# Expert stage: the reshuffle of the activated rows through DRAM moved from the Sync queue to the Scalar queue, with one scratch buffer, one completion semaphore and reordered Scalar and Vector steps

A Trainium2 kernel in raw Bass, reviewed for correctness before it was run.

## The reference

~~~python
import numpy as np
import jax
import jax.numpy as jnp
def _softmax(x, axis=-1):
    return jax.nn.softmax(x, axis=axis)
def _gelu(x):
    return jax.nn.gelu(x, approximate=True)
def _silu(x):
    return jax.nn.silu(x)
def _sigmoid(x):
    return jax.nn.sigmoid(x)
def _layernorm(x, axis=-1, eps=1e-05):
    m = jnp.mean(x, axis=axis, keepdims=True)
    v = jnp.var(x, axis=axis, keepdims=True)
    return (x - m) / jnp.sqrt(v + eps)
def _scatter_add(tgt, idx, src, axis=0):
    return tgt.at[idx].add(src)
def _segment_sum(src, seg, n):
    return jax.ops.segment_sum(src, seg, n)
kernel_name = 'mk_prb_d1_jaxref_r2_1b945c'
def setup_inputs(seed: int=0):
    np.random.seed(seed)
    _w = jnp.asarray
    def _L0_attn_setup():
        import jax, jax.numpy as jnp
        import numpy as np
        D_STATE = 16
        DT_RANK = 6
        EPS = 1e-05
        def layer_norm(x, w, b):
            mu = jnp.mean(x, axis=-1, keepdims=True)
            var = jnp.mean((x - mu) ** 2, axis=-1, keepdims=True)
            return (x - mu) * jax.lax.rsqrt(var + EPS) * w + b
        def selective_scan(u, delta, A, Bp, Cp, Dp):
            delta_A = jnp.exp(jnp.einsum('bld,dn->bldn', delta, A))
            delta_B_u = jnp.einsum('bld,bln,bld->bldn', delta, Bp, u)
            Bsz, L, D = u.shape
            def step(x, inp):
                dA_t, dBu_t, C_t = inp
                x = dA_t * x + dBu_t
                y = jnp.einsum('bdn,bn->bd', x, C_t)
                return (x, y)
            x0 = jnp.zeros((Bsz, D, D_STATE), dtype=u.dtype)
            xs = (jnp.swapaxes(delta_A, 0, 1), jnp.swapaxes(delta_B_u, 0, 1), jnp.swapaxes(Cp, 0, 1))
            _, ys = jax.lax.scan(step, x0, xs)
            y = jnp.swapaxes(ys, 0, 1)
            return y + u * Dp
        def ssm(x, x_proj_W, dt_proj_W, dt_proj_b, A_log, D_param):
            A = -jnp.exp(A_log.astype(jnp.float32))
            dbc = x @ x_proj_W.T
            delta_r = dbc[..., :DT_RANK]
            Bp = dbc[..., DT_RANK:DT_RANK + D_STATE]
            Cp = dbc[..., DT_RANK + D_STATE:]
            delta = jax.nn.softplus(delta_r @ dt_proj_W.T + dt_proj_b) * 0.001
            return selective_scan(x, delta, A, Bp, Cp, D_param.astype(jnp.float32))
        key = jax.random.key(seed)
        ks = jax.random.split(key, 10)
        B, L, C, Din = (16, 1024, 1024, 96)
        A = jnp.tile(jnp.arange(1, D_STATE + 1, dtype=jnp.float32)[None, :], (Din, 1))
        return {'feat_patch': jax.random.normal(ks[0], (B, L, C), dtype=jnp.float32), 'ln_w': jnp.ones((C,), jnp.float32), 'ln_b': jnp.zeros((C,), jnp.float32), 'in_proj_W': jax.random.normal(ks[1], (Din, C), jnp.float32) * (1.0 / np.sqrt(C)), 'conv_w': jax.random.normal(ks[2], (Din, 1, 3), jnp.float32) * 0.3, 'conv_b': jnp.zeros((Din,), jnp.float32), 'x_proj_W': jax.random.normal(ks[3], (DT_RANK + 2 * D_STATE, Din), jnp.float32) * (1.0 / np.sqrt(Din)), 'dt_proj_W': jax.random.normal(ks[4], (Din, DT_RANK), jnp.float32) * (1.0 / np.sqrt(DT_RANK)), 'dt_proj_b': jnp.zeros((Din,), jnp.float32), 'A_log': jnp.log(A), 'D_param': jnp.ones((Din,), jnp.float32), 'out_proj_W': jax.random.normal(ks[5], (C, Din), jnp.float32) * (1.0 / np.sqrt(Din))}
    _L0_attn_in = _L0_attn_setup()
    def _L0_ffn_setup():
        import jax, jax.numpy as jnp
        import numpy as np
        B, S, H = (2, 1024, 1024)
        E, G, TKG, K = (32, 8, 4, 8)
        I, SI = (512, 1024)
        ROUTED_SCALE = 2.5
        def _moe_forward(hidden_states, router_w, router_bias, w_gate, w_up, w_down, sw_gate, sw_up, sw_down):
            x = hidden_states.reshape(-1, H)
            T = x.shape[0]
            logits = x.astype(jnp.float32) @ router_w.astype(jnp.float32)
            scores = jax.nn.sigmoid(logits)
            scores_grouped = (scores + router_bias).reshape(T, G, E // G)
            top2, _ = jax.lax.top_k(scores_grouped, 2)
            group_scores = top2.sum(-1)
            _, top_groups = jax.lax.top_k(group_scores, TKG)
            mask = jnp.ones((T, G), bool).at[jnp.arange(T)[:, None], top_groups].set(False)
            masked = jnp.where(mask[:, :, None], 0.0, scores_grouped).reshape(T, E)
            _, top_k_index = jax.lax.top_k(masked, K)
            tkw = jnp.take_along_axis(scores, top_k_index, axis=-1)
            tkw = tkw / tkw.sum(-1, keepdims=True)
            tkw = (tkw * ROUTED_SCALE).astype(hidden_states.dtype)
            flat_idx = top_k_index.reshape(-1)
            sort_idx = jnp.argsort(flat_idx)
            xs = jnp.repeat(x, K, axis=0)[sort_idx]
            group_sizes = jnp.bincount(flat_idx, length=E).astype(jnp.int32)
            gate = jax.lax.ragged_dot(xs, w_gate, group_sizes)
            up = jax.lax.ragged_dot(xs, w_up, group_sizes)
            down = jax.lax.ragged_dot(jax.nn.silu(gate) * up, w_down, group_sizes)
            unsort = jnp.argsort(sort_idx)
            routed = (down[unsort].reshape(T, K, H) * tkw[..., None]).sum(axis=1)
            shared = jax.nn.silu(x @ sw_gate) * (x @ sw_up) @ sw_down
            return (routed + shared).reshape(hidden_states.shape)
        key = jax.random.key(seed)
        ks = jax.random.split(key, 9)
        def w(k, shape, fan_in):
            return jax.random.normal(k, shape, jnp.float32) / np.float32(np.sqrt(fan_in))
        return dict(hidden_states=jax.random.normal(ks[0], (B, S, H), jnp.float32), router_w=w(ks[1], (H, E), H), router_bias=jnp.zeros((E,), jnp.float32), w_gate=w(ks[2], (E, H, I), H), w_up=w(ks[3], (E, H, I), H), w_down=w(ks[4], (E, I, H), I), sw_gate=w(ks[5], (H, SI), H), sw_up=w(ks[6], (H, SI), H), sw_down=w(ks[7], (SI, H), SI))
    _L0_ffn_in = _L0_ffn_setup()
    _d = {'L0_attn_feat_patch': _L0_attn_in['feat_patch'], 'L0_attn_ln_w': _L0_attn_in['ln_w'], 'L0_attn_ln_b': _L0_attn_in['ln_b'], 'L0_attn_in_proj_W': _L0_attn_in['in_proj_W'], 'L0_attn_conv_w': _L0_attn_in['conv_w'], 'L0_attn_conv_b': _L0_attn_in['conv_b'], 'L0_attn_x_proj_W': _L0_attn_in['x_proj_W'], 'L0_attn_dt_proj_W': _L0_attn_in['dt_proj_W'], 'L0_attn_dt_proj_b': _L0_attn_in['dt_proj_b'], 'L0_attn_A_log': _L0_attn_in['A_log'], 'L0_attn_D_param': _L0_attn_in['D_param'], 'L0_attn_out_proj_W': _L0_attn_in['out_proj_W'], 'L0_ffn_router_w': _L0_ffn_in['router_w'], 'L0_ffn_router_bias': _L0_ffn_in['router_bias'], 'L0_ffn_w_gate': _L0_ffn_in['w_gate'], 'L0_ffn_w_up': _L0_ffn_in['w_up'], 'L0_ffn_w_down': _L0_ffn_in['w_down'], 'L0_ffn_sw_gate': _L0_ffn_in['sw_gate'], 'L0_ffn_sw_up': _L0_ffn_in['sw_up'], 'L0_ffn_sw_down': _L0_ffn_in['sw_down']}
    _x0 = _d['L0_attn_feat_patch']
    _d['L0_attn_feat_patch'] = jax.random.normal(jax.random.fold_in(jax.random.key(seed), 1), (2, 4096, 1024), dtype=_x0.dtype)
    del _x0
    return _d
def reference(L0_attn_feat_patch, L0_attn_ln_w, L0_attn_ln_b, L0_attn_in_proj_W, L0_attn_conv_w, L0_attn_conv_b, L0_attn_x_proj_W, L0_attn_dt_proj_W, L0_attn_dt_proj_b, L0_attn_A_log, L0_attn_D_param, L0_attn_out_proj_W, L0_ffn_router_w, L0_ffn_router_bias, L0_ffn_w_gate, L0_ffn_w_up, L0_ffn_w_down, L0_ffn_sw_gate, L0_ffn_sw_up, L0_ffn_sw_down):
    def _L0_attn_ref(feat_patch, ln_w, ln_b, in_proj_W, conv_w, conv_b, x_proj_W, dt_proj_W, dt_proj_b, A_log, D_param, out_proj_W):
        import jax, jax.numpy as jnp
        import numpy as np
        D_STATE = 16
        DT_RANK = 6
        EPS = 1e-05
        def layer_norm(x, w, b):
            mu = jnp.mean(x, axis=-1, keepdims=True)
            var = jnp.mean((x - mu) ** 2, axis=-1, keepdims=True)
            return (x - mu) * jax.lax.rsqrt(var + EPS) * w + b
        def selective_scan(u, delta, A, Bp, Cp, Dp):
            delta_A = jnp.exp(jnp.einsum('bld,dn->bldn', delta, A))
            delta_B_u = jnp.einsum('bld,bln,bld->bldn', delta, Bp, u)
            Bsz, L, D = u.shape
            def step(x, inp):
                dA_t, dBu_t, C_t = inp
                x = dA_t * x + dBu_t
                y = jnp.einsum('bdn,bn->bd', x, C_t)
                return (x, y)
            x0 = jnp.zeros((Bsz, D, D_STATE), dtype=u.dtype)
            xs = (jnp.swapaxes(delta_A, 0, 1), jnp.swapaxes(delta_B_u, 0, 1), jnp.swapaxes(Cp, 0, 1))
            _, ys = jax.lax.scan(step, x0, xs)
            y = jnp.swapaxes(ys, 0, 1)
            return y + u * Dp
        def ssm(x, x_proj_W, dt_proj_W, dt_proj_b, A_log, D_param):
            A = -jnp.exp(A_log.astype(jnp.float32))
            dbc = x @ x_proj_W.T
            delta_r = dbc[..., :DT_RANK]
            Bp = dbc[..., DT_RANK:DT_RANK + D_STATE]
            Cp = dbc[..., DT_RANK + D_STATE:]
            delta = jax.nn.softplus(delta_r @ dt_proj_W.T + dt_proj_b) * 0.001
            return selective_scan(x, delta, A, Bp, Cp, D_param.astype(jnp.float32))
        residual = feat_patch
        x = layer_norm(feat_patch, ln_w, ln_b)
        x = x @ in_proj_W.T
        x_ncl = jnp.swapaxes(x, 1, 2)
        x_ncl = jax.lax.conv_general_dilated(x_ncl, conv_w, window_strides=(1,), padding=((1, 1),), dimension_numbers=('NCH', 'OIH', 'NCH'), feature_group_count=96)
        x_ncl = x_ncl + conv_b[None, :, None]
        x = jnp.swapaxes(x_ncl, 1, 2)
        x = jax.nn.silu(x)
        y = ssm(x, x_proj_W, dt_proj_W, dt_proj_b, A_log, D_param)
        out = y @ out_proj_W.T
        return out + residual
    def _L0_ffn_ref(hidden_states, router_w, router_bias, w_gate, w_up, w_down, sw_gate, sw_up, sw_down):
        import jax, jax.numpy as jnp
        import numpy as np
        B, S, H = (2, 1024, 1024)
        E, G, TKG, K = (32, 8, 4, 8)
        I, SI = (512, 1024)
        ROUTED_SCALE = 2.5
        def _moe_forward(hidden_states, router_w, router_bias, w_gate, w_up, w_down, sw_gate, sw_up, sw_down):
            x = hidden_states.reshape(-1, H)
            T = x.shape[0]
            logits = x.astype(jnp.float32) @ router_w.astype(jnp.float32)
            scores = jax.nn.sigmoid(logits)
            scores_grouped = (scores + router_bias).reshape(T, G, E // G)
            top2, _ = jax.lax.top_k(scores_grouped, 2)
            group_scores = top2.sum(-1)
            _, top_groups = jax.lax.top_k(group_scores, TKG)
            mask = jnp.ones((T, G), bool).at[jnp.arange(T)[:, None], top_groups].set(False)
            masked = jnp.where(mask[:, :, None], 0.0, scores_grouped).reshape(T, E)
            _, top_k_index = jax.lax.top_k(masked, K)
            tkw = jnp.take_along_axis(scores, top_k_index, axis=-1)
            tkw = tkw / tkw.sum(-1, keepdims=True)
            tkw = (tkw * ROUTED_SCALE).astype(hidden_states.dtype)
            flat_idx = top_k_index.reshape(-1)
            sort_idx = jnp.argsort(flat_idx)
            xs = jnp.repeat(x, K, axis=0)[sort_idx]
            group_sizes = jnp.bincount(flat_idx, length=E).astype(jnp.int32)
            gate = jax.lax.ragged_dot(xs, w_gate, group_sizes)
            up = jax.lax.ragged_dot(xs, w_up, group_sizes)
            down = jax.lax.ragged_dot(jax.nn.silu(gate) * up, w_down, group_sizes)
            unsort = jnp.argsort(sort_idx)
            routed = (down[unsort].reshape(T, K, H) * tkw[..., None]).sum(axis=1)
            shared = jax.nn.silu(x @ sw_gate) * (x @ sw_up) @ sw_down
            return (routed + shared).reshape(hidden_states.shape)
        return _moe_forward(hidden_states, router_w, router_bias, w_gate, w_up, w_down, sw_gate, sw_up, sw_down)
    x = L0_attn_feat_patch
    xn = _layernorm(x, axis=-1)
    x = x + _L0_attn_ref(xn, L0_attn_ln_w, L0_attn_ln_b, L0_attn_in_proj_W, L0_attn_conv_w, L0_attn_conv_b, L0_attn_x_proj_W, L0_attn_dt_proj_W, L0_attn_dt_proj_b, L0_attn_A_log, L0_attn_D_param, L0_attn_out_proj_W) + _L0_ffn_ref(xn, L0_ffn_router_w, L0_ffn_router_bias, L0_ffn_w_gate, L0_ffn_w_up, L0_ffn_w_down, L0_ffn_sw_gate, L0_ffn_sw_up, L0_ffn_sw_down)
    return x
_drawn_inputs = setup_inputs
def setup_inputs(seed=0):
    import zlib
    import numpy as np
    out = dict(_drawn_inputs(seed))
    spreads = {'L0_attn_ln_w': (1.0, 0.2),
     'L0_attn_ln_b': (0.0, 0.524),
     'L0_attn_conv_b': (0.0, 0.1),
     'L0_attn_dt_proj_b': (0.0, 2.0),
     'L0_attn_D_param': (1.0, 0.6),
     'L0_ffn_router_bias': (0.0, 0.342)}
    factors = {'L0_attn_x_proj_W': 6.057, 'L0_attn_dt_proj_W': 8.0, 'L0_attn_A_log': 8.0}
    for name, (base, spread) in spreads.items():
        noise = np.random.default_rng([zlib.crc32(name.encode()), seed]).standard_normal(out[name].shape)
        drawn = base * np.exp(spread * noise) if base else spread * noise
        out[name] = jnp.asarray(drawn.astype(out[name].dtype))
    for name, factor in factors.items():
        out[name] = (out[name] * factor).astype(out[name].dtype)
    return out
~~~

## The kernel before

This version passed the check below.

Parts that the change does not touch are left out, as marked.

~~~python
import concourse.bass as bass
from concourse import mybir
from contextlib import ExitStack
F32 = mybir.dt.float32
F32R = mybir.dt.float32r
BF16 = mybir.dt.bfloat16
I32 = mybir.dt.int32
U32 = mybir.dt.uint32
ALU = mybir.AluOpType
ACT = mybir.ActivationFunctionType
AX = mybir.AxisListType
P = 128
H = 1024
KH = H // P
E, G, TKG, K = 32, 8, 4, 8
EG = E // G
I = 512
KI = I // P
SH = 2
D, N, R = 96, 16, 6
PG = P // N
NG = D // PG
C = 512
J = C // P
EPS = 1e-5
ROUTED_SCALE = 2.5
NCH = 6
NST = NCH
WC = 2048
PLAN = 5 * P
PLAN_STEPS = 22
# ... lines 32 to 34 left out
class Steps:
    def __init__(self, eng, sem, base=0, passed=None):
        self.eng, self.sem, self.base, self.passed, self.n = eng, sem, base, passed, 0
    def __call__(self, ins, apart=False):
# ... lines 39 to 42 left out
        else:
            self.eng.wait_ge(self.sem, self.base + self.n)
def bc(ap, axis, shape):
    return ap.unsqueeze(axis).to_broadcast(shape)
def product(nc, dst, hi, lo, whi, wlo, cols, begin, end):
    m = nc.tensor.matmul
# ... lines 49 to 64 left out
def route_stage(nc, T, B, io):
    (x, xn_d, xs_d, z_d, out, table, rw, ipw, lnw, lnb, rbias, w_all, cnt_base, slots, payload) = io
    NC = T // C
    CPB = NC // B
    NT = T // P
    FILL = 512
    FILLS = 16 * (E * T // (P * FILL) + 3)
    JK = J * K
    with ExitStack() as ctx:
        def sb(name, shape, dt=F32):
            return ctx.enter_context(nc.sbuf_tensor(name, shape, dt))
        def ring(name, shape, dt=F32, n=2):
            return [sb(f"{name}{i}", shape, dt) for i in range(n)]
        def pb(name, shape, dt=F32):
            return ctx.enter_context(nc.psum_tensor(name, shape, dt))
        def sem(name):
            return ctx.enter_context(nc.semaphore(name))
# ... lines 82 to 184 left out
        sg_ready = sem("sg_ready")
        av_ready = sem("av_ready")
        ta_done = sem("ta_done")
        ah_ready = sem("ah_ready")
# ... lines 189 to 215 left out
        def known(c, n):
            return isinstance(c, int) and c == n
        def ends(c, k, d):
            return isinstance(c, int) and c * J + k + d >= NT
        @block.sync
        def _(sp):
# ... lines 222 to 299 left out
        def _(pool):
# ... lines 301 to 332 left out
            def scatter(c, r, part):
                wait_apart(pool, pool_passed, slots_ready, c + 1)
                for n in range(part * K, part * K + K):
                    g.indirect_dma_start(
                        out=table, out_offset=bass.IndirectOffsetOnAxis(ap=slots[r][:, n:n + 1], axis=0),
                        in_=payload[r][:, n], in_offset=None).then_inc(scattered[r], 16)
            def chunk(c, r):
# ... lines 340 to 370 left out
        def _(act):
            a = nc.scalar
            def x_high(c, k):
                t = c * J + k
                for h in range(2):
# ... lines 376 to 379 left out
                for h in range(2):
                    if h == 0 and not (known(c, 0) and k == 0):
                        act.wait_ge(lg_done, t)
                    a.activation(xnT[:, 4 * h:4 * h + 4], tx[h][:], ACT.Copy).then_inc(xnT_ready, 1)
            def a_high(t):
                act.wait_ge(ta_done, t + 1)
                a.activation(a_hi[:], ta[:], ACT.Copy).then_inc(ah_ready, 1)
# ... lines 387 to 394 left out
            def chunk(c, r):
                for k in range(J):
                    t = c * J + k
                    if not (known(c, 0) and k == 0):
                        a_high(t - 1)
                    if k == 2 and not known(c, 0):
                        z_row(c - 1, 1 - r)
# ... lines 402 to 405 left out
                    if not ends(c, k, 1):
                        x_high(*later(c, k, 1))
            for q in range(NCH):
                act.wait_ge(staged[q % 2], q // 2 * 16 + 16)
                a.activation(w_hi[q][:], stage[q % 2], ACT.Copy).then_inc(split_hi, 1)
                if q == 1:
                    x_high(0, 0)
            chunks(act, chunk)
            a_high(NT - 1)
            z_row(NC - 1, 1)
        @block.tensor
        def _(pe):
# ... lines 418 to 426 left out
            pe.wait_ge(prep_done, 2)
            def turn_rows(c, k):
                t = c * J + k
                pe.wait_ge(xn_ready, t + 1)
# ... lines 431 to 465 left out
            def down(c, k):
                t = c * J + k
                pe.wait_ge(al_ready, t)
                for h in range(2):
                    if not ends(c, k, 0):
                        pe.wait_ge((sg_ready, av_ready)[h], t + 1)
                    down_half(nc, pd[h][:], a_hi, a_lo, w_hi, w_lo, h).then_inc(down_done, 1)
            def chunk(c, r):
                for k in range(J):
                    t = c * J + k
                    begun = not (known(c, 0) and k == 0)
                    pe.wait_ge(xl_ready, t * 2 + 2)
                    if not begun:
                        pe.wait_ge(split_lo, 2)
                    if not (known(c, 0) and k < 2):
                        pe.wait_ge(y_ready, t * 2 - 3)
                    gate_or_up(nc, pg[:], x_hi[k % 2], x_lo[k % 2], w_hi, w_lo, 0).then_inc(gate_done, 1)
                    if not begun:
                        pe.wait_ge(split_lo, 4)
                    if not (known(c, 0) and k < 2):
                        pe.wait_ge(y_ready, t * 2 - 2)
                    gate_or_up(nc, pu[:], x_hi[k % 2], x_lo[k % 2], w_hi, w_lo, 2).then_inc(up_done, 1)
                    if not ends(c, k, 1):
                        turn_rows(*later(c, k, 1))
                    if known(c, 0) and k == 1:
                        pe.wait_ge(split_lo, 6)
                    if begun:
                        down(c, k)
                    if not ends(c, k, 1):
# ... lines 495 to 497 left out
                    if k == 3 and not known(c, 0):
                        ranks(c - 1)
                    pe.wait_ge(av_ready, t + 1)
                    if not ends(c, k, 1):
                        pe.wait_ge(xnT_ready, t * 2 + 3)
# ... lines 503 to 505 left out
                    last.then_inc(ta_done, 1)
            turn_rows(0, 0)
            project(0, 0, 0)
            chunks(pe, chunk)
# ... lines 510 to 513 left out
        def _(dve):
# ... lines 515 to 531 left out
            LN = 4
            RT = 24
# ... lines 534 to 557 left out
            def weights_low(q):
                dve.wait_ge(split_hi, q + 1)
                v.tensor_tensor(w_lo[q][:], stage[q % 2], w_hi[q][:], ALU.subtract).then_inc(split_lo, 1)
            def x_low(c, k):
                t = c * J + k
                for h in range(2):
# ... lines 564 to 570 left out
                    v.tensor_tensor(x_lo[k % 2][:, 4 * h:4 * h + 4], tx[h][:], x_hi[k % 2][:, 4 * h:4 * h + 4],
                                    ALU.subtract).then_inc(xl_ready, 1)
            def a_low(t):
                dve.wait_ge(ah_ready, t + 1)
                v.tensor_tensor(a_lo[:], ta[:], a_hi[:], ALU.subtract).then_inc(al_ready, 1)
            def activated(t):
                dve.wait_ge(sg_ready, t + 1)
                dve.wait_ge(up_done, t + 1)
                v.tensor_tensor(sg[:], pu[:], sg[:], ALU.mult).then_inc(av_ready, 1)
            def summed(c, k):
                t = c * J + k
# ... lines 582 to 672 left out
            def chunk(c, r):
                for k in range(J):
                    t = c * J + k
                    begun = not (known(c, 0) and k == 0)
                    if begun:
                        a_low(t - 1)
                    if not ends(c, k, 2):
                        norms(*later(c, k, 2), r if k < 2 else 1 - r)
                    activated(t)
                    if not ends(c, k, 1):
                        x_low(*later(c, k, 1))
                    if begun:
                        summed(*later(c, k, -1))
                    if k == 0 and not (known(c, 0) or known(c, 1)):
# ... lines 687 to 691 left out
            for q in range(2):
                weights_low(q)
            x_low(0, 0)
            for q in range(2, NCH):
                weights_low(q)
            chunks(dve, chunk)
            a_low(NT - 1)
            route(NC - 2, 0, 3)
            route(NC - 1, 1, 0)
# ... lines 701 to 704 left out
def scan_stage(nc, T, B, io):
    (xs_d, z_d, out, table, convw, convb, xpT, xpB, xpC, dtT, dtb, alog, dpar, opT, w_all, slots, payload) = io
    NC = T // C
    CPB = NC // B
    NT = T // P
    JK = J * K
    LEFT = (J // 2 + J) * K
    with ExitStack() as ctx:
        def sb(name, shape, dt=F32):
            return ctx.enter_context(nc.sbuf_tensor(name, shape, dt))
        def ring(name, shape, dt=F32, n=2):
            return [sb(f"{name}{i}", shape, dt) for i in range(n)]
        def pb(name, shape, dt=F32):
            return ctx.enter_context(nc.psum_tensor(name, shape, dt))
        def sem(name):
            return ctx.enter_context(nc.semaphore(name))
# ... lines 721 to 787 left out
        sg_ready = sem("sg_ready")
        av_ready = sem("av_ready")
        ta_done = sem("ta_done")
        ah_ready = sem("ah_ready")
# ... lines 792 to 817 left out
        def known(c, n):
            return isinstance(c, int) and c == n
        def last_of(s):
            return known(s, NC - 1)
# ... lines 822 to 881 left out
        def _(pool):
# ... lines 883 to 902 left out
            def scatter(n):
                c, col = ((0, JK // 2 + n) if n < JK // 2 else (1, n - JK // 2))
                g.indirect_dma_start(
                    out=table, out_offset=bass.IndirectOffsetOnAxis(ap=slots[c][:, col:col + 1], axis=0),
                    in_=payload[c][:, col], in_offset=None).then_inc(scattered, 16)
            def chunk(s, r):
# ... lines 909 to 931 left out
        def _(act):
# ... lines 933 to 966 left out
            def hc_high(s, q):
# ... lines 968 to 971 left out
                a.activation(hc_hi[q % 2][:], hc[:], ACT.Copy).then_inc(hh_ready, 1)
            def a_high(t):
                act.wait_ge(ta_done, t + 1)
                a.activation(a_hi[:], ta[:], ACT.Copy).then_inc(ah_ready, 1)
# ... lines 976 to 981 left out
            def chunk(s, r):
                for q in range(NG):
# ... lines 984 to 1004 left out
                    if q % 3 == 2 and not known(s, 0):
                        a_high(t)
            act.wait_ge(loaded, 160)
            a.activation(a_exp[:], a_log[:], ACT.Exp).then_inc(a_ready, 1)
# ... lines 1009 to 1017 left out
            for k in range(J):
                gated(NT - J + k)
                a_high(NT - J + k)
        @block.tensor
        def _(pe):
# ... lines 1023 to 1057 left out
            def slot(s, r, q):
# ... lines 1059 to 1066 left out
                if not last_of(s):
# ... lines 1068 to 1073 left out
                    if q == 7:
                        C_rows(s + 1, 1 - r)
            def gate(t, k, begun):
                q = k % 2
                pe.wait_ge(x_loaded[q], (t - k) * 16 + (k // 2 * 32 + 32))
                if begun:
                    pe.wait_ge(sum_ready, t * 2 - 3)
                gate_or_up(nc, pg[:], x_hi[q], x_lo[q], w_hi, w_lo, 0).then_inc(gate_done, 1)
            def up(t, k, begun):
                q = k % 2
                if begun:
                    pe.wait_ge(sum_ready, t * 2 - 2)
                gate_or_up(nc, pu[:], x_hi[q], x_lo[q], w_hi, w_lo, 2).then_inc(up_done, 1)
            def turn_activated(t):
                pe.wait_ge(av_ready, t + 1)
                if not known(t, 0):
                    pe.wait_ge(al_ready, t)
# ... lines 1091 to 1093 left out
            def down_tile(t, chunk_done, j, y, end=False):
                pe.wait_ge(al_ready, t + 1)
                pe.wait_ge(y_ready, chunk_done)
                for h in range(2):
                    if not end:
                        pe.wait_ge((sg_ready, av_ready)[h], t + 2)
                    down_half(nc, pd[h][:], a_hi, a_lo, w_hi, w_lo, h, False)
                    m(pd[h][:], y[:, j * P:(j + 1) * P], w_o[:, h * 512:(h + 1) * 512], start=False, stop=True)\
                        .then_inc(down_done, 1)
            def ffn_tile(mth, k, r, between):
                t = mth * J + k
                begun = not (known(mth, 0) and k < 2)
                gate(t, k, begun)
                between(0)
                up(t, k, begun)
                between(1)
                if k:
# ... lines 1111 to 1134 left out
        def _(dve):
# ... lines 1136 to 1143 left out
            ST = 11
# ... lines 1145 to 1203 left out
            def weights_low(q):
                dve.wait_ge(split_hi, q + 1)
                cols = slice(q % 2 * H, q % 2 * H + H)
                v.tensor_tensor(w_lo[q // 2][:, cols], bs[q % 2], w_hi[q // 2][:, cols], ALU.subtract)\
                    .then_inc(split_lo, 1)
            def a_low(t):
                dve.wait_ge(ah_ready, t + 1)
                v.tensor_tensor(a_lo[:], ta[:], a_hi[:], ALU.subtract).then_inc(al_ready, 1)
            def activated(t):
                dve.wait_ge(sg_ready, t + 1)
                dve.wait_ge(up_done, t + 1)
                v.tensor_tensor(sg[:], pu[:], sg[:], ALU.mult).then_inc(av_ready, 1)
            def summed(t, k, h):
                q = k % 2
# ... lines 1218 to 1225 left out
            def chunk(s, r):
                for q in range(NG):
                    k = q // 3
                    t = s * J + (k - J)
                    ffn = not known(s, 0)
                    begun = ffn and not (known(s, 1) and k == 0)
                    if q % 3 == 1 and ffn:
                        activated(t)
                    if q + 1 < NG:
                        advance(s, r, q + 1)
# ... lines 1236 to 1252 left out
                    if known(s, 0):
                        weights_low(q)
                    if q % 3 == 1 and begun:
                        summed(t - 1, (k - 1) % J, 0)
                    if q % 3 == 2 and begun:
                        summed(t - 1, (k - 1) % J, 1)
                    if q % 3 == 2 and ffn:
                        a_low(t)
            clear_state(1)
            convolve(0, 0)
# ... lines 1263 to 1269 left out
            for k in range(J):
                t = NT - J + k
                activated(t)
                for h in range(2):
                    summed(t - 1, (k - 1) % J, h)
                a_low(t)
            for h in range(2):
                summed(NT - 1, J - 1, h)
def wait_past(eng, sem, value, passed=None):
    if not isinstance(value, int) or value > 0:
        if passed:
            wait_apart(eng, passed, sem, value)
        else:
            eng.wait_ge(sem, value)
def plan_stage(nc, T, cnt_base, plan, plan_d):
    starts, experts, fresh, runs, kinds = plan
    NF = PLAN // P
    PAD = E * T
    with ExitStack() as ctx:
        def sb(name, shape, dt=F32):
            return ctx.enter_context(nc.sbuf_tensor(name, shape, dt))
# ... lines 1291 to 1308 left out
        made = ctx.enter_context(nc.semaphore("made"))
        done = ctx.enter_context(nc.semaphore("done"))
        listed = ctx.enter_context(nc.semaphore("listed"))
# ... lines 1312 to 1365 left out
def expert_stage(nc, T, io, plan):
    (xn_d, out, table, w_all, a_d) = io
    starts, experts, fresh, runs, kinds = plan
    xn_q = xn_d.rearrange("t (a c) -> (t a) c", a=4)
    NB = T * K // P + E
    PAD = E * T
    with ExitStack() as ctx:
        def sb(name, shape, dt=F32):
            return ctx.enter_context(nc.sbuf_tensor(name, shape, dt))
        def pb(name, shape, dt=F32):
            return ctx.enter_context(nc.psum_tensor(name, shape, dt))
        def sem(name):
            return ctx.enter_context(nc.semaphore(name))
# ... lines 1379 to 1390 left out
        a_lo = sb("a_lo", [P, KI, P], F32R)
        sg = sb("sg", [P, I])
        av = sb("av", [P, I])
        aq = sb("aq", [P, 4, I // 4])
        aT = sb("aT", [P, I])
        y = [sb(f"y{i}", [P, H]) for i in range(2)]
        pg = pb("pg", [P, I])
        pu = pb("pu", [P, I])
        pd = [pb(f"pd{i}", [P, 512]) for i in range(2)]
        staged = [sem(f"staged{i}") for i in range(NCH)]
        gathered = [sem(f"gathered{i}") for i in range(2)]
        quads_loaded = [sem(f"quads_loaded{i}") for i in range(2)]
        quads_made = sem("quads_made")
        idx_loaded = [sem(f"idx_loaded{i}") for i in range(2)]
        quarters_set = sem("quarters_set")
        pool_passed = sem("pool_passed")
        sp_passed = sem("sp_passed")
        act_passed = sem("act_passed")
        dve_passed = sem("dve_passed")
        pe_passed = sem("pe_passed")
        gate_done = sem("gate_done")
        up_done = sem("up_done")
        turned = sem("turned")
        a_stored = [sem(f"a_stored{i}") for i in range(2)]
        a_loaded = sem("a_loaded")
        a_turned = sem("a_turned")
        down_done = sem("down_done")
        sg_ready = sem("sg_ready")
        av_ready = sem("av_ready")
        xh_ready = sem("xh_ready")
        xl_ready = sem("xl_ready")
        ah_ready = sem("ah_ready")
        al_ready = sem("al_ready")
        split_hi = [sem(f"{name}_hi") for name in ("gate", "up", "down")]
        split_lo = [sem(f"{name}_lo") for name in ("gate", "up", "down")]
        gate_weights = sem("gate_weights")
        up_weights = sem("up_weights")
        down_weights = sem("down_weights")
        y_ready = sem("y_ready")
        added = sem("added")
        block = ctx.enter_context(nc.Block())
        def through(eng, passed, tile, rest=None):
            def one(t, q):
                with eng.If(value_of(eng, kinds, t, 2) > 1):
                    tile(t, q)
                with eng.Else():
                    if rest:
# ... lines 1438 to 1440 left out
                            eng.sem_inc(passed, 1)
                    eng.sem_inc(passed, 1)
            for q in range(2):
                tile(q, q)
            with eng.Fori(1, NB // 2) as i:
                for q in range(2):
                    one(i * 2 + q, q)
        @block.sync
        def _(sp):
            def load(t, qs):
                e = value_of(sp, experts, t, E - 1)
                run = value_of(sp, runs, t, E, 1)
                for q in qs:
                    if q % 2 == 0:
                        sp.wait_ge(split_lo[q // 2], run * 2)
                    sp.dma_start(stage[q][:], w_all[bass.ds(e * NCH + q, 1)]
                                 .rearrange("a p c -> (a p) c")).then_inc(staged[q], 16)
            def load_quads(t, q):
                first = value_of(sp, starts, t, PAD)
                for a in range(4):
                    sp.dma_start(quads[q][32 * a:32 * a + 32],
                                 table[bass.ds(first, P)].rearrange("(g j) w -> j g w", g=4))\
                        .then_inc(quads_loaded[q], 16)
            def shuffle(t, q, i):
                sp.wait_ge(av_ready, t + 1)
                for n in range(4):
                    sp.dma_start(a_d[q].rearrange("(a j g c) -> g j a c", a=4, j=32, g=4)[n],
                                 av[32 * n:32 * n + 32].rearrange("j (a c) -> j a c", a=4)).then_inc(a_stored[q], 16)
                sp.wait_ge(a_stored[q], i * 64 + 64)
                wait_past(sp, a_turned, t)
                sp.dma_start(aq[:].rearrange("p g c -> p (g c)"), a_d[q].rearrange("(p c) -> p c", p=P))\
                    .then_inc(a_loaded, 16)
            def tile(t, q, i):
                sp.wait_ge(quads_made, t + 1)
                load_quads(t + 2, q)
                shuffle(t, q, i)
                with sp.If(value_of(sp, fresh, t + 1, 1) > 0):
                    load(t + 1, (4, 5))
                with sp.Else():
                    sp.sem_inc(sp_passed, 1)
                with sp.If(value_of(sp, fresh, t + 2, 1) > 0):
                    load(t + 2, (0, 1, 2, 3))
                with sp.Else():
                    sp.sem_inc(sp_passed, 1)
                first = value_of(sp, starts, t, PAD)
                wait_past(sp, added, (t - 1) * 16)
                sp.dma_start(idx_s[q][:], table[bass.ds(first, P)]).then_inc(idx_loaded[q], 16)
                sp.sem_inc(sp_passed, 1)
            for q in range(2):
                load_quads(q, q)
            e = value_of(sp, experts, 0, E - 1)
            for q in range(NCH):
                sp.dma_start(stage[q][:], w_all[bass.ds(e * NCH + q, 1)].rearrange("a p c -> (a p) c"))\
                    .then_inc(staged[q], 16)
            for q in range(2):
                tile(q, q, 0)
            with sp.Fori(1, NB // 2) as i:
                for q in range(2):
                    with sp.If(value_of(sp, kinds, i * 2 + q, 2) > 1):
# ... lines 1500 to 1503 left out
        def _(pool):
            g = nc.gpsimd
            def gather(t, q, half, begun=True):
                wait_apart(pool, pool_passed, quads_loaded[q], half * 64 + 64)
                if begun:
                    wait_apart(pool, pool_passed, gathered[q], half * 64)
                g.tensor_scalar(idx_q[q][:], quads[q][:, :, 0], 4.0, quarter[:, 0:1], ALU.mult, ALU.add)\
                    .then_inc(quads_made, 1)
                if begun:
                    wait_apart(pool, pool_passed, turned, t - 1)
                wait_apart(pool, pool_passed, quads_made, t + 1)
                for n in range(4):
                    g.indirect_dma_start(out=xq[q][:, n], out_offset=None, in_=xn_q,
                                         in_offset=bass.IndirectOffsetOnAxis(ap=idx_q[q][:, n:n + 1], axis=0))\
                        .then_inc(gathered[q], 16)
            def add(t, q, half):
                wait_apart(pool, pool_passed, y_ready, t * 2 + 2)
                wait_past(pool, added, t * 16, pool_passed)
                wait_apart(pool, pool_passed, idx_loaded[q], half * 16 + 16)
                g.indirect_dma_start(out=out, out_offset=bass.IndirectOffsetOnAxis(ap=idx_s[q][:, 0:1], axis=0),
                                     in_=y[q][:], in_offset=None, compute_op=ALU.add).then_inc(added, 16)
            def tile(t, q, half):
                gather(t + 2, q, half + 1)
                if not (isinstance(t, int) and t == 0):
                    add(t - 1, 1 - q, half - 1 + q)
            for n in range(4):
                if n:
# ... lines 1531 to 1536 left out
                tile(q, q, 0)
            with pool.Fori(1, NB // 2) as i:
                for q in range(2):
                    t = i * 2 + q
                    with pool.If(value_of(pool, kinds, t, 2) > 1):
                        tile(t, q, i)
                    with pool.Else():
                        with pool.If(value_of(pool, kinds, t, 2) > 0):
                            add(t - 1, 1 - q, i - 1 + q)
                            wait_apart(pool, pool_passed, added, t * 16)
                        with pool.Else():
                            pool.sem_inc(pool_passed, 1)
                        pool.sem_inc(pool_passed, 1)
        @block.scalar
        def _(act):
            a = nc.scalar
            def high(run, q):
                act.wait_ge(staged[q], run * 16 + 16)
                a.activation(w_hi[q][:], stage[q][:], ACT.Copy).then_inc(split_hi[q // 2], 1)
            def x_high(t, q):
                act.wait_ge(turned, t + 1)
                a.activation(x_hi[q][:].rearrange("p b (g j) -> p b g j", g=4),
                             xT[:].rearrange("p (g b j) -> p b g j", g=4, b=KH), ACT.Copy).then_inc(xh_ready, 1)
            def a_high(t):
                act.wait_ge(a_turned, t + 1)
                wait_past(act, down_done, t * 2)
                a.activation(a_hi[:].rearrange("p b (g j) -> p b g j", g=4),
                             aT[:].rearrange("p (g b j) -> p b g j", g=4, b=KI), ACT.Copy).then_inc(ah_ready, 1)
            def down_high(t):
                run = 0 if isinstance(t, int) else value_of(act, runs, t, E)
                wait_past(act, down_done, t * 2)
                for k in (4, 5):
                    high(run, k)
            def begin(t):
                a_high(t - 1)
                if isinstance(t, int):
                    down_high(t - 1)
                else:
                    with act.If(value_of(act, fresh, t - 1, 1) > 0):
                        down_high(t - 1)
                    with act.Else():
                        act.sem_inc(act_passed, 1)
            def tile(t, q):
                if not (isinstance(t, int) and t == 0):
                    begin(t)
                x_high(t + 1, 1 - q)
                act.wait_ge(gate_done, t + 1)
                wait_past(act, av_ready, t)
                a.activation(sg[:], pg[:], ACT.Silu).then_inc(sg_ready, 1)
                with act.If(value_of(act, fresh, t + 1, 1) > 0):
                    run = value_of(act, runs, t + 1, E)
                    for k in (0, 1):
                        high(run, k)
                with act.Else():
                    act.sem_inc(act_passed, 1)
                with act.If(value_of(act, fresh, t + 1, 1) > 0):
                    run = value_of(act, runs, t + 1, E)
                    act.wait_ge(up_done, t + 1)
                    for k in (2, 3):
                        high(run, k)
                with act.Else():
                    act.sem_inc(act_passed, 1)
                act.sem_inc(act_passed, 1)
            def rest(t, q):
                begin(t)
            for k in range(2):
                high(0, k)
            x_high(0, 0)
            for k in range(2, 4):
                high(0, k)
            through(act, act_passed, tile, rest)
        @block.vector
        def _(dve):
            v = nc.vector
            def low(run, q):
                dve.wait_ge(split_hi[q // 2], run * 2 + (q % 2 + 1))
                return v.tensor_tensor(w_lo[q][:], stage[q][:], w_hi[q][:], ALU.subtract)\
                    .then_inc(split_lo[q // 2], 1)
            def lows(t, qs, known=None):
                run = value_of(dve, runs, t, E) if known is None else known
                for k in qs:
                    low(run, k)
                wait_apart(dve, dve_passed, split_lo[qs[0] // 2], run * 2 + 2)
            def turn_rows(t, q, half):
                dve.wait_ge(gathered[q], half * 64 + 64)
                wait_past(dve, xh_ready, t)
                v.transpose(xT[:], xq[q][:].rearrange("p g c -> p (g c)")).then_inc(turned, 1)
            def x_low(t, q):
                dve.wait_ge(xh_ready, t + 1)
                v.tensor_tensor(x_lo[q][:].rearrange("p b (g j) -> p b g j", g=4),
                                xT[:].rearrange("p (g b j) -> p b g j", g=4, b=KH),
                                x_hi[q][:].rearrange("p b (g j) -> p b g j", g=4), ALU.subtract).then_inc(xl_ready, 1)
            def turn_activated(t):
                dve.wait_ge(a_loaded, t * 16 + 16)
                v.transpose(aT[:], aq[:].rearrange("p g c -> p (g c)")).then_inc(a_turned, 1)
            def a_low(t):
                dve.wait_ge(ah_ready, t + 1)
                v.tensor_tensor(a_lo[:].rearrange("p b (g j) -> p b g j", g=4),
                                aT[:].rearrange("p (g b j) -> p b g j", g=4, b=KI),
                                a_hi[:].rearrange("p b (g j) -> p b g j", g=4), ALU.subtract).then_inc(al_ready, 1)
            def scaled(t, q, h, half):
                dve.wait_ge(down_done, t * 2 + h + 1)
                if h == 0:
                    dve.wait_ge(idx_loaded[q], half * 16 + 16)
                    wait_past(dve, added, (t - 1) * 16)
                v.tensor_scalar(y[q][:, h * 512:(h + 1) * 512], pd[h][:], idx_s[q][:, 1:2].bitcast(F32), None,
                                ALU.mult).then_inc(y_ready, 1)
            def begin(t):
                turn_activated(t - 1)
                a_low(t - 1)
                if isinstance(t, int):
                    lows(t - 1, (4, 5), 0)
                else:
                    with dve.If(value_of(dve, fresh, t - 1, 1) > 0):
                        lows(t - 1, (4, 5))
                    with dve.Else():
                        dve.sem_inc(dve_passed, 1)
                dve.sem_inc(down_weights, 1)
            def tile(t, q):
                half = (t - q) // 2
                begun = not (isinstance(t, int) and t == 0)
                if begun:
                    begin(t)
                turn_rows(t + 1, 1 - q, half + q)
                x_low(t + 1, 1 - q)
                with dve.If(value_of(dve, fresh, t + 1, 1) > 0):
                    lows(t + 1, (0, 1))
                with dve.Else():
                    dve.sem_inc(dve_passed, 1)
                dve.sem_inc(gate_weights, 1)
                dve.wait_ge(sg_ready, t + 1)
                dve.wait_ge(up_done, t + 1)
                if begun:
                    dve.wait_ge(a_stored[1 - q], half * 64 + q * 64)
                v.tensor_tensor(av[:], pu[:], sg[:], ALU.mult).then_inc(av_ready, 1)
                with dve.If(value_of(dve, fresh, t + 1, 1) > 0):
                    lows(t + 1, (2, 3))
                with dve.Else():
                    dve.sem_inc(dve_passed, 1)
                dve.sem_inc(up_weights, 1)
                if begun:
                    for h in range(2):
                        scaled(t - 1, 1 - q, h, (t - q) // 2 - 1 + q)
            def rest(t, q):
                begin(t)
                for h in range(2):
                    scaled(t - 1, 1 - q, h, (t - q) // 2 - 1 + q)
            turn_rows(0, 0, 0)
            lows(0, (0, 1), 0)
            dve.sem_inc(gate_weights, 1)
            x_low(0, 0)
            lows(0, (2, 3), 0)
            dve.sem_inc(up_weights, 1)
            through(dve, dve_passed, tile, rest)
        @block.tensor
        def _(pe):
            def down(t):
                pe.wait_ge(al_ready, t + 1)
                pe.wait_ge(down_weights, t + 1)
                wait_past(pe, y_ready, t * 2)
                for h in range(2):
                    down_half(nc, pd[h][:], a_hi, a_lo, w_hi, w_lo, h).then_inc(down_done, 1)
            def tile(t, q):
                pe.wait_ge(xl_ready, t + 1)
                pe.wait_ge(gate_weights, t + 1)
                wait_past(pe, sg_ready, t)
                gate_or_up(nc, pg[:], x_hi[q], x_lo[q], w_hi, w_lo, 0).then_inc(gate_done, 1)
                pe.wait_ge(up_weights, t + 1)
                wait_past(pe, av_ready, t)
                gate_or_up(nc, pu[:], x_hi[q], x_lo[q], w_hi, w_lo, 2).then_inc(up_done, 1)
                if not (isinstance(t, int) and t == 0):
                    down(t - 1)
            through(pe, pe_passed, tile, lambda t, q: down(t - 1))
def build(nc, A, T, B):
    NC = T // C
    rows = E * T + C
    plan_d = nc.dram_tensor("tile_list", [5, PLAN], I32, kind="Internal").ap()
    xn_d = nc.dram_tensor("xn_rows", [T + P, H], F32, kind="Internal").ap()
    xs_d = nc.dram_tensor("xn_turned", [2 * T // P, P, H], F32R, kind="Internal").ap()
    z_d = nc.dram_tensor("z_rows", [D, (NC + 2) * (C + 2)], F32, kind="Internal").ap()
    a_d = [nc.dram_tensor(f"activated{i}", [P * I], F32, kind="Internal").ap() for i in range(2)]
    table = nc.dram_tensor("slot_table", [rows, 2], I32, kind="Internal").ap()
    with ExitStack() as ctx:
        def sb(name, shape, dt):
            return ctx.enter_context(nc.sbuf_tensor(name, shape, dt))
        cnt_base = sb("cnt_base", [P, E], F32)
        with ExitStack() as part:
            slots = [part.enter_context(nc.sbuf_tensor(f"slots{i}", [P, J * K], U32)) for i in range(2)]
            payload = [part.enter_context(nc.sbuf_tensor(f"payload{i}", [P, J * K, 2], I32)) for i in range(2)]
            route_stage(nc, T, B, (A["x"], xn_d, xs_d, z_d, A["out"], table, A["rw"], A["ipw"], A["lnw"], A["lnb"],
                                   A["rbias"], A["w_all"], cnt_base, slots, payload))
            scan_stage(nc, T, B, (xs_d, z_d, A["out"], table, A["convw"], A["convb"], A["xpT"], A["xpB"], A["xpC"],
                                  A["dtT"], A["dtb"], A["alog"], A["dpar"], A["opT"], A["w_all"], slots, payload))
        plan = [sb(name, [1, PLAN], I32) for name in ("starts", "experts", "fresh", "runs", "kinds")]
        plan_stage(nc, T, cnt_base, plan, plan_d)
        expert_stage(nc, T, (xn_d, A["out"], table, A["w_all"], a_d), plan)
def layouts(x, ln_w, ln_b, in_proj_W, conv_w, conv_b, x_proj_W, dt_proj_W, dt_proj_b, A_log, D_param, out_proj_W,
            router_w, router_bias, w_gate, w_up, w_down, sw_gate, sw_up, sw_down):
    import numpy as np
    def halves(w):
        return w.reshape(H, SH, I).transpose(1, 0, 2)
    def quarters(w):
        return w.reshape(E, 4, KH, P // 4, I).transpose(0, 2, 1, 3, 4).reshape(E, H, I)
    gate = np.concatenate([quarters(w_gate), halves(sw_gate)])
# ... lines 1741 to 1747 left out
    T = x.shape[0] * x.shape[1]
    return {
        "x": x.reshape(T, H), "rw": router_w, "ipw": in_proj_W.T, "lnw": ln_w.reshape(KH, P).T,
        "lnb": ln_b.reshape(KH, P).T, "rbias": router_bias, "convw": conv_w.reshape(D, 3),
        "convb": conv_b.reshape(D, 1), "xpT": x_proj_W[:R].T, "xpB": np.tile(x_proj_W[R:R + N].T, (1, PG)),
        "xpC": np.tile(x_proj_W[R + N:].T, (1, PG)), "dtT": dt_proj_W.T, "dtb": dt_proj_b.reshape(D, 1),
# ... lines 1754 to 1756 left out
def kernel(**inputs):
# ... lines 1758 to 1764 left out
    B, L = names["x"].shape[:2]
    T = B * L
    nc = bacc.Bacc("TRN2", target_bir_lowering=False, num_devices=1)
    A = {k: nc.dram_tensor(f"in_{k}", v.shape, _mybir.dt.from_np(v.dtype), kind="ExternalInput").ap()
         for k, v in arrays.items()}
    A["out"] = nc.dram_tensor("out_rows", [T + P, H], F32, kind="ExternalOutput").ap()
# ... lines 1771 to 1774 left out
~~~

## The change

The activated rows of each expert tile go to DRAM and come back in another layout before the Vector engine transposes them. The change issues those DMAs from the Scalar queue, so that Sync keeps only weight, quad and index loads and no longer waits on the activation. The reload of tile t-1 is issued at the start of tile t, and the turning and splitting of tile t+1's inputs run while it is in flight; the down weights are split before the activation halves. Store and reload now strictly alternate, so one DRAM buffer and one counter replace the two pairs.

~~~diff
--- before.py
+++ after.py
@@ -1410,9 +1410,9 @@
         pe_passed = sem("pe_passed")
         gate_done = sem("gate_done")
         up_done = sem("up_done")
         turned = sem("turned")
-        a_stored = [sem(f"a_stored{i}") for i in range(2)]
+        a_stored = sem("a_stored")
         a_loaded = sem("a_loaded")
         a_turned = sem("a_turned")
         down_done = sem("down_done")
         sg_ready = sem("sg_ready")
@@ -1460,21 +1460,11 @@
                 for a in range(4):
                     sp.dma_start(quads[q][32 * a:32 * a + 32],
                                  table[bass.ds(first, P)].rearrange("(g j) w -> j g w", g=4))\
                         .then_inc(quads_loaded[q], 16)
-            def shuffle(t, q, i):
-                sp.wait_ge(av_ready, t + 1)
-                for n in range(4):
-                    sp.dma_start(a_d[q].rearrange("(a j g c) -> g j a c", a=4, j=32, g=4)[n],
-                                 av[32 * n:32 * n + 32].rearrange("j (a c) -> j a c", a=4)).then_inc(a_stored[q], 16)
-                sp.wait_ge(a_stored[q], i * 64 + 64)
-                wait_past(sp, a_turned, t)
-                sp.dma_start(aq[:].rearrange("p g c -> p (g c)"), a_d[q].rearrange("(p c) -> p c", p=P))\
-                    .then_inc(a_loaded, 16)
             def tile(t, q, i):
                 sp.wait_ge(quads_made, t + 1)
                 load_quads(t + 2, q)
-                shuffle(t, q, i)
                 with sp.If(value_of(sp, fresh, t + 1, 1) > 0):
                     load(t + 1, (4, 5))
                 with sp.Else():
                     sp.sem_inc(sp_passed, 1)
@@ -1556,8 +1546,18 @@
             def x_high(t, q):
                 act.wait_ge(turned, t + 1)
                 a.activation(x_hi[q][:].rearrange("p b (g j) -> p b g j", g=4),
                              xT[:].rearrange("p (g b j) -> p b g j", g=4, b=KH), ACT.Copy).then_inc(xh_ready, 1)
+            def store_activated(t):
+                act.wait_ge(av_ready, t + 1)
+                for n in range(4):
+                    a.dma_start(a_d.rearrange("(a j g c) -> g j a c", a=4, j=32, g=4)[n],
+                                av[32 * n:32 * n + 32].rearrange("j (a c) -> j a c", a=4)).then_inc(a_stored, 16)
+            def load_activated(t):
+                act.wait_ge(a_stored, t * 64 + 64)
+                wait_past(act, a_turned, t)
+                a.dma_start(aq[:].rearrange("p g c -> p (g c)"), a_d.rearrange("(p c) -> p c", p=P))\
+                    .then_inc(a_loaded, 16)
             def a_high(t):
                 act.wait_ge(a_turned, t + 1)
                 wait_past(act, down_done, t * 2)
                 a.activation(a_hi[:].rearrange("p b (g j) -> p b g j", g=4),
@@ -1567,20 +1567,23 @@
                 wait_past(act, down_done, t * 2)
                 for k in (4, 5):
                     high(run, k)
             def begin(t):
-                a_high(t - 1)
                 if isinstance(t, int):
                     down_high(t - 1)
                 else:
                     with act.If(value_of(act, fresh, t - 1, 1) > 0):
                         down_high(t - 1)
                     with act.Else():
                         act.sem_inc(act_passed, 1)
+                a_high(t - 1)
             def tile(t, q):
-                if not (isinstance(t, int) and t == 0):
+                begun = not (isinstance(t, int) and t == 0)
+                if begun:
+                    load_activated(t - 1)
+                x_high(t + 1, 1 - q)
+                if begun:
                     begin(t)
-                x_high(t + 1, 1 - q)
                 act.wait_ge(gate_done, t + 1)
                 wait_past(act, av_ready, t)
                 a.activation(sg[:], pg[:], ACT.Silu).then_inc(sg_ready, 1)
                 with act.If(value_of(act, fresh, t + 1, 1) > 0):
@@ -1588,8 +1591,9 @@
                     for k in (0, 1):
                         high(run, k)
                 with act.Else():
                     act.sem_inc(act_passed, 1)
+                store_activated(t)
                 with act.If(value_of(act, fresh, t + 1, 1) > 0):
                     run = value_of(act, runs, t + 1, E)
                     act.wait_ge(up_done, t + 1)
                     for k in (2, 3):
@@ -1597,8 +1601,9 @@
                 with act.Else():
                     act.sem_inc(act_passed, 1)
                 act.sem_inc(act_passed, 1)
             def rest(t, q):
+                load_activated(t - 1)
                 begin(t)
             for k in range(2):
                 high(0, k)
             x_high(0, 0)
@@ -1642,33 +1647,32 @@
                 v.tensor_scalar(y[q][:, h * 512:(h + 1) * 512], pd[h][:], idx_s[q][:, 1:2].bitcast(F32), None,
                                 ALU.mult).then_inc(y_ready, 1)
             def begin(t):
                 turn_activated(t - 1)
-                a_low(t - 1)
                 if isinstance(t, int):
                     lows(t - 1, (4, 5), 0)
                 else:
                     with dve.If(value_of(dve, fresh, t - 1, 1) > 0):
                         lows(t - 1, (4, 5))
                     with dve.Else():
                         dve.sem_inc(dve_passed, 1)
                 dve.sem_inc(down_weights, 1)
+                a_low(t - 1)
             def tile(t, q):
                 half = (t - q) // 2
                 begun = not (isinstance(t, int) and t == 0)
+                turn_rows(t + 1, 1 - q, half + q)
+                x_low(t + 1, 1 - q)
                 if begun:
                     begin(t)
-                turn_rows(t + 1, 1 - q, half + q)
-                x_low(t + 1, 1 - q)
                 with dve.If(value_of(dve, fresh, t + 1, 1) > 0):
                     lows(t + 1, (0, 1))
                 with dve.Else():
                     dve.sem_inc(dve_passed, 1)
                 dve.sem_inc(gate_weights, 1)
                 dve.wait_ge(sg_ready, t + 1)
                 dve.wait_ge(up_done, t + 1)
-                if begun:
-                    dve.wait_ge(a_stored[1 - q], half * 64 + q * 64)
+                wait_past(dve, a_stored, t * 64)
                 v.tensor_tensor(av[:], pu[:], sg[:], ALU.mult).then_inc(av_ready, 1)
                 with dve.If(value_of(dve, fresh, t + 1, 1) > 0):
                     lows(t + 1, (2, 3))
                 with dve.Else():
@@ -1713,9 +1717,9 @@
     plan_d = nc.dram_tensor("tile_list", [5, PLAN], I32, kind="Internal").ap()
     xn_d = nc.dram_tensor("xn_rows", [T + P, H], F32, kind="Internal").ap()
     xs_d = nc.dram_tensor("xn_turned", [2 * T // P, P, H], F32R, kind="Internal").ap()
     z_d = nc.dram_tensor("z_rows", [D, (NC + 2) * (C + 2)], F32, kind="Internal").ap()
-    a_d = [nc.dram_tensor(f"activated{i}", [P * I], F32, kind="Internal").ap() for i in range(2)]
+    a_d = nc.dram_tensor("activated", [P * I], F32, kind="Internal").ap()
     table = nc.dram_tensor("slot_table", [rows, 2], I32, kind="Internal").ap()
     with ExitStack() as ctx:
         def sb(name, shape, dt):
             return ctx.enter_context(nc.sbuf_tensor(name, shape, dt))
~~~

## The check

The check is the build for the chip, then a run in the instruction-level simulator with its race detector on. The run must end, and the outputs must be finite and agree with the reference within bounds. The ways it can end:

A. it passes
B. a data race: two accesses to the same memory (SBUF, PSUM or DRAM) that nothing orders, a PSUM bank conflict among them
C. a semaphore race: a wait that different increments can meet, or an increment or clear that is not ordered with a wait and can change what the wait sees
D. deadlock or hang: instructions wait on each other for ever, whether the build finds the cycle, the simulator stops, or the run times out
E. NaN or inf turns up in an output or on the way
F. wrong values: finite, but they differ from the reference by more than the check allows
G. a read of memory that was never written or still holds another tile's data, or an access out of bounds
H. the build refuses the kernel: no space, an operand or instruction that the hardware rules do not allow, or a check of the builder such as low-precision accumulation
I. the chip stops the program with an error

## The review, before the run

**a_d, now a single buffer.** This is the riskiest place.
- Store then reload: `act.wait_ge(a_stored, t * 64 + 64)` asks for all four DMAs of tile t, at 16 each. Store(t+1) comes later on the same engine, so no later increment can fill the count. This full-count wait is what the Trainium skill's "DMA: Bandwidth & Descriptors" demands before a dependent DMA.
- Reload(t-1) then store(t): nothing in `store_activated` waits on `a_loaded`, but a chain does. Vector's `turn_activated(t-1)` waits `a_loaded >= 16t` and increments `a_turned`. Scalar's unconditional `a_high(t-1)` in `begin(t)` waits `a_turned >= t`, and `store_activated(t)` follows it. At t=1, `a_high(0)` waits for 1, so the first reuse is covered.

**av.** The DMAs read it after `av_ready >= t+1`. Vector overwrites it after `wait_past(dve, a_stored, t * 64)`, which means all stores through t-1. Store(t) needs the `av_ready` that follows this wait, so the count cannot run ahead.

**aq, aT.** Reload(t) waits `a_turned >= t`, so transpose t-1 has read `aq`. That transpose had already waited for its `a_loaded` count, so the counter is clean. `aT` is rewritten after Vector's `a_low(t-2)` waited `ah_ready`, so Scalar's read is finished.

**a_hi, a_lo.** `a_high(t-1)` waits `down_done >= 2(t-1)`, so down(t-2) has finished with both. `a_low` follows through `ah_ready`.

**x_hi, x_lo after the reorder.** `x_high(t+1)` used to follow `a_high(t-1)`, which implied up(t-1) was done. Now Scalar has passed `av_ready >= t` in `store_activated(t-1)`, and Vector's multiply had waited `up_done >= t`. The buffer read by gate and up of t-1 is therefore free. `x_low(t+1)` is covered by Vector's own `up_done` wait. `xT` is still guarded by `xh_ready` in `turn_rows`.

**Down weights.** `down_high(t-1)` has its own `down_done` wait and does not lean on `a_high`. Scalar does `down_high` then `a_high`; Vector does `lows` then `a_low`. The two orders match.

**Sync without the shuffle.** It loses the `av_ready` pacing, but each remaining load carries its own guard. Quads wait `quads_made`, stages wait `split_lo`, and `idx_s` waits `added >= 16(t-1)`, which also implies `scaled(t-2)` through `y_ready`.

**Deadlock.**
- With tiles t-1 and t both fresh, Sync in tile t-1 holds at `load(t,(4,5))` for `lows(t-1,(4,5))`, in Vector's tile t.
- Vector reaches it after `turn_rows(t+1)`. That needs gather(t+1), whose quads were issued at the head of Sync's tile t-1, before the hold.
- `x_low(t+1)` needs `x_high(t+1)`, which needs store(t-1) and `turned >= t+2`. `down_high(t-1)` needs a stage loaded in Sync's tile t-2.
- Sync then loads weights 0–3 for t+1, before Scalar wants them after silu(t).
- `store_activated(t)` stands after highs 0 and 1, which Vector needs before its multiply, and before highs 2 and 3, which Vector needs only after it.

No cycle is found.

**Tail.** `rest` now issues `load_activated(t-1)` before `begin(t)`, so the last tile's transpose gets its data.

**Shapes and numerics.** The access patterns are identical, with `a_d` now one AP. The Scalar queue may issue plain DMAs. PSUM waits and arithmetic are unchanged.

**Least trusted.** The `a_d` reuse rests on a chain through another engine rather than a direct wait, though every link is unconditional. Second is the size of the merged counter. With T=8192, NB is 544, so `a_stored` can approach 544·64 = 34816, where the largest split counter reached about 17408. Nothing shown limits a semaphore to less.

Chances: A 88%, B 3%, C 2%, D 3%, E 0.5%, F 1%, G 0.5%, H 1.5%, I 0.5%.

Forecast: A

## The result

The version failed with a data race.

~~~text
RaceCondition: Single-core race (core 0)
WRITE(xT) without proper synchronization with prior op READ(xT) which is DVE instruction #3316, but this WRITE is only synchronized with DVE instructions through #3315.
Prior Instruction I-15972 : DVE TensorTensor wait:S[xh_ready]>=2 out=[dt.float32r@x_lo1_set:[[1024, 128], [1, 1024]]] in=[dt.float32@xT_set:[[1024, 128], [32, 8], [256, 4], [1, 32]], dt.float32r@x_hi1_set:[[1024, 128], [1, 1024]]] op=AluOpType.subtract  update:S[xl_ready]++1
Current Instruction I-16050 : DVE StreamTranspose wait:S[xh_ready]>=2 out=[dt.float32@xT_set:[[1024, 128], [1, 1024]]] in=[dt.float32@xq0_set:[[1024, 128], [1, 1024]]]  update:S[turned]++1
~~~

## The repair

A later version passed the same check. Against the failing version:

~~~diff
--- before.py
+++ after.py
@@ -1618,19 +1618,19 @@
                 return v.tensor_tensor(w_lo[q][:], stage[q][:], w_hi[q][:], ALU.subtract)\
                     .then_inc(split_lo[q // 2], 1)
             def lows(t, qs, known=None):
                 run = value_of(dve, runs, t, E) if known is None else known
                 for k in qs:
                     low(run, k)
                 wait_apart(dve, dve_passed, split_lo[qs[0] // 2], run * 2 + 2)
             def turn_rows(t, q, half):
                 dve.wait_ge(gathered[q], half * 64 + 64)
-                wait_past(dve, xh_ready, t)
+                wait_past(dve, xl_ready, t)
                 v.transpose(xT[:], xq[q][:].rearrange("p g c -> p (g c)")).then_inc(turned, 1)
             def x_low(t, q):
                 dve.wait_ge(xh_ready, t + 1)
                 v.tensor_tensor(x_lo[q][:].rearrange("p b (g j) -> p b g j", g=4),
                                 xT[:].rearrange("p (g b j) -> p b g j", g=4, b=KH),
                                 x_hi[q][:].rearrange("p b (g j) -> p b g j", g=4), ALU.subtract).then_inc(xl_ready, 1)
             def turn_activated(t):
                 dve.wait_ge(a_loaded, t * 16 + 16)
                 v.transpose(aT[:], aq[:].rearrange("p g c -> p (g c)")).then_inc(a_turned, 1)
~~~

## Why

**The two instructions.** The prior one is the `TensorTensor` of `x_low`: it waits `xh_ready>=2` and writes `x_lo1`. In `x_low(t, q)` the wait is `dve.wait_ge(xh_ready, t + 1)`, so this is t=1, issued in Vector's `tile(0, 0)`. The current one is the transpose of `turn_rows`: it waits `xh_ready>=2` and reads `xq0`. Its wait is `wait_past(dve, xh_ready, t)`, so t=2, issued at the head of `tile(1, 1)`. `x_low(1)` reads `xT`, and `turn_rows(2)` overwrites it.

**Why the wait does not help.** `xh_ready >= 2` says that Scalar's `x_high(1)` has read `xT`. `x_low(1)` waited for that same value before it began, so the value cannot say that `x_low(1)` has finished. It does reach back through `x_high(1)`, which waits `turned >= 2`, to the transpose of `turn_rows(1)`, the Vector operation printed directly before `x_low(1)`. That fits "only synchronized with DVE instructions through #3315" against the read at #3316, though the message does not name #3315.

**Other waits in between.** At t=0 `begun` is false, so `tile(0)` runs neither `begin` nor `scaled`.
- `sg_ready >= 1` and `up_done >= 1` lead back to gate and up of tile 0, which wait `xl_ready >= 1`, that is `x_low(0)`.
- `wait_past(dve, a_stored, t * 64)` has the value 0 and is skipped.
- `gathered[0] >= 128` in `turn_rows(2)` leads to the gather for tile 2, whose wait on `turned` is 1.

None reaches `x_low(1)`. Among the steps printed, only a fresh tile 1 would help, since `lows(1, (0, 1))` then waits for later Vector results. The path that was run did not get that ordering.

**What ordered it before.** `tile(1)` began with `begin(1)`, and `turn_activated(0)` waits `a_loaded >= 16`. Sync's `shuffle(0)` issued that load only after `av_ready >= 1`. The multiply that raises `av_ready` stands after `x_low(1)` on Vector, so the wait covered the read by accident. Moving `turn_rows` and `x_low` above `begin(t)` removed the cover.

**Later trips, traced in the code only.** From `tile(1)` on, `x_low(t+1)` is followed by `begin(t)`. The wait on `sg_ready` comes from a Scalar activation that stands after `a_high(t-1)`, which waited for `turn_activated(t-1)`; that transpose stands after `x_low(t+1)` on Vector. So the read is ordered again before `turn_rows(t+2)`. The gap appears to be the step from tile 0 to tile 1. No run shows the later trips of the failing version by themselves.

**The repair.** Its one changed line is `wait_past(dve, xl_ready, t)` in `turn_rows`. `xl_ready` reaches t when `x_low(t-1)` completes, so `turn_rows(2)` waits for the read named in the message. Scalar's read stays covered, because `x_low(t-1)` itself waited for `xh_ready >= t`. It cannot deadlock, as `x_low(t-1)` stands earlier on the same engine; at t=0 the wait is skipped. This adds the missing order on every trip, so it removes the cause and does not merely quiet the check.

The single `a_d`, the merged `a_stored`, the Scalar queue and the reordering of `begin` are all unchanged in the version that passed. Only the moved `turn_rows` and `x_low` exposed the gap.

## On a chip

Harm on a chip looks unlikely, but nothing shown proves it absent: the overwrite stands behind the read in one in-order Vector queue, with the `av` multiply between them. The Trainium skill page "VectorE: DVE Perf Modes" says that its DRAIN does not make a same-engine read-after-write safe, and that one intervening Vector operation removed the stale reads it measured. It gives no measurement of one Vector instruction overwriting what an earlier one reads, so this rests on that page and the code order; no chip run is shown.

## The review in hindsight

The step that went wrong is "`xT` is still guarded by `xh_ready` in `turn_rows`." It assumed that Scalar's `x_high` is the only reader of `xT` that matters. `x_low` also reads it, and waits for the same `xh_ready` value before it starts, so that semaphore cannot report its end.

The review asked what the moved `begin` had been supplying for `x_hi` and `x_lo`, but not for `xT`. Listing both readers of `xT`, then looking for a wait between `x_low(1)` and `turn_rows(2)` that proves the read complete, would have shown that, unless tile 1 is fresh, none is left at t=0, where `begin` and `scaled` are skipped.

The `aT` line has the same omission: it closes Scalar's read and leaves out the read by `a_low`. There another chain holds, through `a_loaded` and `av_ready`. The `a_d` chain, named as least trusted, was sound.

## What to carry to other kernels

When steps are reordered on one engine, list every reader of each reused buffer, those on the same engine included, and find the wait that proves each read complete. A semaphore value that a reader waits for before it starts says nothing about its end; look for a wait on the value that the reader's own completion brings about, or on something that can only follow it. Trace the first trips separately, because conditional steps skipped there may carry the only ordering.
